# A change to a kernel

A Trainium2 kernel in raw Bass. Each change is traced through the code before it is run; then its result is given, and at the end why.

## The inputs

From the reference program:

~~~python
kernel_name = 'mk_cond_seq_d2_seqx_r4_0ed798'
~~~

The reference program's inputs, by name, type and shape:

~~~text
x: float32 [8, 512, 256]
itok_B_0_15: int32 [8]
itok_B_34_63: int32 [8]
fside_Bx16xSxS_0: float32 [8, 16, 512, 512]
mask_Bx1xSxS_bk0: bool [8, 1, 512, 512]
L0_cond_down_W: float32 [64, 256]
L0_cond_down_b: float32 [64]
L0_cond_up_W: float32 [256, 64]
L0_cond_up_b: float32 [256]
L0_cond_expert_W: float32 [16, 64, 64]
L0_cond_expert_b: float32 [16, 64]
L0_cond_domain_emb: float32 [16, 64]
L0_cond_ln_gamma: float32 [256]
L0_cond_ln_beta: float32 [256]
L1_cond_W_ada: float32 [256, 512]
L1_cond_b_ada: float32 [512]
L1_cond_Wq: float32 [256, 256]
L1_cond_bq: float32 [256]
L1_cond_Wk: float32 [256, 256]
L1_cond_bk: float32 [256]
L1_cond_Wv: float32 [256, 256]
L1_cond_bv: float32 [256]
L1_cond_Wo: float32 [256, 256]
L1_cond_bo: float32 [256]
L1_cond_W1: float32 [256, 1024]
L1_cond_b1: float32 [1024]
L1_cond_W2: float32 [1024, 256]
L1_cond_b2: float32 [256]
L1_cond_g2: float32 [256]
L1_cond_beta2: float32 [256]
~~~

## The kernel

This version passes the check below. Parts that the changes do not touch are left out, as marked.

~~~python
from contextlib import ExitStack
import numpy as np
import concourse.bass as bass
from concourse import mybir
F32 = mybir.dt.float32
BF16 = mybir.dt.bfloat16
I32 = mybir.dt.int32
U8 = mybir.dt.uint8
ALU = mybir.AluOpType
ACT = mybir.ActivationFunctionType
P = 128
B, S, D = 8, 512, 256
H, HD = 16, 16
A, E = 64, 16
F = 1024
EPS = 1e-5
CH = 256
NCH = B * S // CH
CT = D // P
FT = F // P
GH = 4
NG = H // GH
TI = 2 * H
# ... lines 24 to 29 stand in the diff
BIG = 3.0e38
K_SLOTS = 5
DVE_MOVES = (9, 11, 12, 14, 16, 18, 21, 24, 25, 26, 28)
LAST_DVE_MOVES = DVE_MOVES + (30,)
RUNS = [(0, 3, 1), (48, 3, 2), (96, 2, 0)]
PE_AT = dict(up=0.3, v=(1.0, 2.0), q=(8.6, 10.0), xt1=12.6, k=(15.6, 16.3), down=(24.3, 25.3),
             pv=(13.6, 21.6, 29.6, 5.6), spread=(22.3, 6.3))
ACT_AT = dict(q=(11.0, 12.3), widen=(18.3, 2.3), spread=(23.6, 7.0), k=(17.0, 18.0), xT1=14.0, gelu=26.6)
DVE_AT = dict(x1=1.6, st0=2.3, mv0=2.6, v=3.0, n1=4.0, n2=6.3, st1=7.0, mv1=7.6, m1=8.3, m2=10.6, q=(11.6, 13.0),
              k=(17.6, 18.6), recip=(17.6, 1.6), ctx=(24.6, 8.6))
SP_AT = dict(tail=1.0, x=3.0, q=13.6, stack=(17.0, 19.0, 26.0), mask=12.0, mod=12.3, xt=27.0, k=19.6,
             keys=(20.3, 22.0, 27.0))
POOL_AT = dict(rs0=6, rs1=8, xs=10, mask=16, rs2=16)
# ... lines 43 to 49 stand in the diff
TWO_PI = 2 * np.pi
C1 = 6.28125
C2 = float(np.round((TWO_PI - C1) * 2**21) / 2**21)
C3 = float(TWO_PI - C1 - C2)
MAGIC = 1.5 * 2.0**23
PI_IN = 3.1415925
def stages(i):
    return dict(attn=0 <= i < NCH, prev=1 <= i <= NCH, nxt=0 <= i + 1 < NCH, pre=0 <= i + 2 < NCH,
                qv=0 <= i + 1 < NCH, down=i % 2 == 1 and 0 <= i + 3 < NCH)
def mid_at(m):
    at = MID
    if m == NCH - 2:
        at = dict(wo=(10.0, 10.3), x2=11.6, st2=12.3, mv2=13.3, copy=14.0, hn=16.0, ht=17.3)
    if m == NCH - 1:
        at = dict(wo=(9.6, 10.0), x2=10.3, st2=10.6, mv2=11.0, copy=11.3, hn=12.0, ht=12.3)
    return absolute(at, m + 1)
def ffn_at(f):
    at, i = dict(FFN, hT=FFN["hT"] - TI), f + 2
    if f == NCH - 3:
        at = dict(at, w1=(0.3, 1.0, 2.0, 3.0, 5.0, 5.3, 10.6, 11.0), tanh=(2.3, 4.3, 7.0, 12.3),
                  gate=(3.3, 5.3, 8.0, 13.3), w2=(5.6, 8.0, 12.0, 15.3, 16.0, 16.6, 17.0, 18.0), out=19.3, store=20.0)
    if f == NCH - 2:
        i = f + 1
        at = dict(hT=18.3, w1=(19.0, 20.0, 20.3, 21.0, 24.0, 24.6, 25.0, 26.0), tanh=(21.3, 22.3, 25.6, 27.3),
                  gate=(22.3, 23.3, 26.3, 28.0), w2=(26.6, 27.0, 28.0, 29.0, 29.3, 29.6, 30.3, 31.3), out=32.3,
                  store=33.0)
    if f == NCH - 1:
        i = f + 1
        at = dict(hT=13.0, w1=(14.0, 14.3, 14.6, 15.0, 15.3, 15.6, 16.0, 16.3), tanh=(14.6, 15.3, 16.0, 16.6),
                  gate=(15.0, 15.6, 16.3, 17.0), w2=(17.3, 17.6, 18.0, 18.3, 18.6, 19.0, 19.3, 19.6), out=20.0,
                  store=21.0)
# ... lines 81 to 84 left out
def wait(eng, sem, value):
    if value <= 0:
        return
    eng.wait_ge(sem, value)
# ... lines 89 to 105 left out
def build(nc, x, x_t, t_tok, e_tok, bias, mask, downT, upT, up_b, experts, gamma, beta,
# ... lines 107 to 116 left out
    q_rows = q_d.rearrange("c m n (d e) t -> c m (n d) e t", e=8)
    k_rows = k_d.rearrange("c m n (d e) t -> c m (n d) e t", e=8)
    emb_d = dram("emb_rows", (B, 2 * D), F32)
    with ExitStack() as ctx:
# ... lines 121 to 126 left out
        ident = sb("ident", [P, P])
        down_w = sb("down_w", [P, CT, A])
        fold = sb("fold", [A + 1, B, D])
        wq_s = sb("wq_s", [P, CT, D])
        wk_s = sb("wk_s", [P, CT, D])
        wv_s = sb("wv_s", [P, CT, D])
        wo_s = sb("wo_s", [P, CT, D])
        w1_s = sb("w1_s", [P, CT, F])
        w2_s = sb("w2_s", [P, FT, D])
        gamma_r = sb("gamma_r", [P, D])
        beta_r = sb("beta_r", [P, D])
        bo_r = sb("bo_r", [P, D])
        bv_r = sb("bv_r", [P, D])
        b2_r = sb("b2_r", [P, D])
        vec = sb("vec", [P, 18])
# ... lines 142 to 146 left out
        stq = sb("stq", [P, H, CH], BF16)
        stk = sb("stk", [P, 2, H, CH], BF16)
# ... lines 149 to 158 left out
        qb = sb("qb", [P, 3, 2 * CH], BF16)
        kb = [sb(f"kb{n}", [P, 3, 2 * CH], BF16) for n in range(2)]
# ... lines 161 to 165 left out
        sums = sb("sums", [P, 2, H])
# ... lines 167 to 188 left out
        ew_t = pt0[0:A + 1, 2144:2144 + B * (A + 1)].rearrange("p (b o) -> p b o", b=B)
        ada_r = pt0[:, 2688:3200]
        emb_s = pt0[0:B, 3200:3712]
        sm = pt0[:, 3712:3968].rearrange("p (k n) -> p k n", n=2 * B)
# ... lines 193 to 195 left out
        b1_diag = spare[:, 0:F].rearrange("p (f n) -> p f n", n=P)
# ... lines 197 to 199 left out
        sc = [ps("sc0"), ps("sc1")]
        tp = [ps("tp0"), ps("tp1")]
        pv = ps("pv")
        la, lb, lc = ps("la"), ps("lb"), ps("lc")
        def norm_bank(a):
            return sc[0] if a == 1 else la
        def q_bank(c):
            return tp[0] if c == 0 else lb
        def v_bank(c):
            return tp[1] if c == 0 else lb
# ... lines 210 to 217 stand in the diff
            return hn if a == 1 else xm
        def w1_bank(f, p):
            banks = {NCH - 1: (lc, sc[0], sc[1], tp[0]), NCH - 2: (lc, lb, lc, lb), NCH - 3: (lc, lb, lc, lc)}
            return banks.get(f, (lc, lc, lc, lc))[p]
        def w1_fix_bank(half):
            return (lc, la)[half]
        def inverse_bank(ri):
            return sc[0] if ri == 2 * NCH - 1 else pv
        def tanh_of(f, p):
            return mask_f[:, p % 2, :] if f == NCH - 1 else th[:, :]
        names = """
            vec_in down_in ada_in up_in norm_in k_w_in q_w_in v_w_in b2_in wo_in ffn_w_in expert0_in experts_in
            idx_ready setup_act setup_chain eff0 eff emb_sum emb_ready emb_out turned0 turned spread0
            spread fold_sum folded scaled w1_parts p_w1_sums a_w1_scaled d_w1 mask_in mask_ready masked
            sc_ready smax probs pt_ready copied_v copied_a pv_done x_in x1_in xt_in p_down
# ... lines 233 to 239 stand in the diff
        stk_in = [sem(f"stk_in{g}") for g in range(NG)]
        k_out = [[sem(f"k_out{e}{m}") for m in range(2)] for e in range(2)]
        q0_out = sem("q0_out")
        block = ctx.enter_context(nc.Block())
        @block.sync
        def _(sp):
            def load(sem_name, pairs):
                for dst, src in pairs:
                    sp.dma_start(dst, src).then_inc(s[sem_name], 16)
            def load_bias(n):
                wait(sp, s["pt_ready"], 2 * (n - NB) + 2)
                i, hh = n // H, n % H
                sp.dma_start(bias_s[:, n % NB, :, :], bias_v[(i // 2) * H + head_of(hh), i % 2]
                             ).then_inc(bias_in[n % NB], 16)
            def load_mask(i):
                wait(sp, s["mask_ready"], i)
                sp.dma_start(mask_raw[:, :, :], mask_v[i // 2, i % 2]).then_inc(s["mask_in"], 16)
            def store_queries(c):
                sp.wait_ge(s["d_q"], c + 1)
# ... lines 259 to 261 left out
            def store_keys(c):
                sp.wait_ge(s["d_k"], c + 1)
# ... lines 264 to 269 left out
            def store_early_keys(c, m):
                if m == 0:
                    sp.wait_ge(s["half_lo"], c + 1)
                else:
                    sp.wait_ge(s["d_k"], c + 1)
                cols = slice(m * CH, (m + 1) * CH)
                sp.dma_start(k_d[c, m, 0:3].rearrange("n p t -> p n t"), kb[c][:, :, cols]).then_inc(k_out[c % 2][m], 16)
                sp.dma_start(k_d[c, m, 3:5].rearrange("n p t -> p n t"), kb[c][:, 0:2, cols]).then_inc(k_out[c % 2][m], 16)
            def load_queries(i, g):
                wait(sp, s["sc_ready"], TI * (i - 1) + TG * (g + 1))
                sp.wait_ge(s["q_out"], 32 * (i + 1))
                if i == 0:
                    sp.wait_ge(q0_out, 16)
                for row, parts, _ in RUNS:
                    n = parts * HD
                    sp.dma_start(stq[row:row + n, GH * g:GH * g + GH, :],
                                 q_rows[i, g % 2, 0:n, GH * (g // 2):GH * (g // 2) + GH, :]).then_inc(stq_in[g], 16)
            def load_half_keys(b, g, e):
                wait(sp, s["sc_ready"], TI * (2 * b - 1) + TG * (g + 1))
                sp.wait_ge(k_out[e][g % 2], 32 * (b + 1))
                for row, parts, k0 in RUNS:
                    n = parts * HD
                    sp.dma_start(stk[row:row + n, e, GH * g:GH * g + GH, :],
                                 k_rows[2 * b + e, g % 2, k0 * HD:k0 * HD + n, GH * (g // 2):GH * (g // 2) + GH, :]
                                 ).then_inc(stk_in[g], 16)
# ... lines 295 to 297 left out
            def load_x(a):
                wait(sp, s["d_x1"], 1 if a == 2 else a if a > 2 else 0)
                if a == 1:
                    sp.dma_start(outb[:, :].rearrange("p (j n) -> p j n", j=2), x_v[a]).then_inc(s["x1_in"], 16)
                else:
                    sp.dma_start(xin[:, :, :], x_v[a]).then_inc(s["x_in"], 16)
            def load_xt(b):
                wait(sp, s["p_down"], b)
                sp.dma_start(xT[:, :, :], xt_v[b]).then_inc(s["xt_in"], 16)
            def load_mod(b):
                sp.wait_ge(s["emb_out"], 16)
                sp.wait_ge(s["d_xm"], 2 * b)
                sp.dma_start(mod[:, :], emb_d[b:b + 1].to_broadcast([P, 2 * D])).then_inc(s["mod_in"], 16)
# ... lines 311 to 318 left out
            sp.wait_ge(s["idx_ready"], 1)
            load_expert(0, "expert0_in")
            load_x(0)
            load_x(1)
            load("ada_in", [(w_ada_s, w_ada.rearrange("(c p) n -> p c n", p=P)),
                            (ada_r, b_ada.to_broadcast([P, 2 * D]))])
            for b in range(1, B):
                load_expert(b, "experts_in")
            load_xt(1)
# ... lines 328 to 355 stand in the diff
                def steps(t, at):
# ... lines 357 to 362 stand in the diff
                            load_keys(i // 2, NG - 1)
                    if pre and a + 1 < NCH and t == AT["x"]:
                        load_x(a + 1)
                    if qv and t == AT["q"]:
                        store_queries(c)
                    if nxt and t in AT["stack"]:
                        load_queries(i + 1, AT["stack"].index(t))
# ... lines 370 to 379 left out
                    for f in range(max(0, i - 2), min(i, NCH)):
                        if at == ffn_at(f)["store"]:
                            sp.wait_ge(s["d_out"], f + 1)
                            sp.dma_start(out_v[f], outb[:, :].rearrange("p (j n) -> p j n", j=2)
                                         ).then_inc(s["out_out"], 16)
# ... lines 385 to 387 left out
            sp.wait_ge(s["out_out"], 16 * NCH)
        @block.gpsimd
        def _(pool):
            count = [0]
            def link(ins):
                count[0] += 1
# ... lines 394 to 399 stand in the diff
                n = H * i + hh
                pool.wait_ge(bias_in[n % NB], 16 * (n // NB + 1))
                pool.wait_ge(s["mask_ready"], i + 1)
                tile = bias_s[:, n % NB, :, :]
                pool.tensor_tensor(tile, mask_f[:, :, :], tile, ALU.subtract).then_inc(s["masked"], 1)
            def convert_mask(i):
                pool.wait_ge(s["mask_in"], 16 * (i + 1))
                wait(pool, s["masked"], H * i)
# ... lines 408 to 421 left out
            def residual(a):
                pool.wait_ge(s["d_xm"], a + 1)
                wait(pool, s["d_x2"], a - XR + 1)
                if a == 0:
                    pool.wait_ge(s["v_w_in"], 48)
                pool.tensor_tensor(xs[:, a % XR, :, :], rows_out(a)[:, :, :],
                                   bo_r[:, :].unsqueeze(1).to_broadcast([P, 2, D]), ALU.add).then_inc(s["g_xs"], 1)
            ok, bad = sm[:, 2, 0:B], sm[:, 3, 0:B]
            def effective(b0, b1):
# ... lines 431 to 436 left out
                link(pool.tensor_tensor(ew_fin[:, b0:b1, :], ident[0:A, 0:A].unsqueeze(1).to_broadcast([A, n, A]),
                                        badb, ALU.mult))
                pool.tensor_tensor(ew_t[0:A, b0:b1, A], ew_all[:, b0:b1, A], ew_all[:, b0:b1, A + 1], ALU.add
                                   ).then_inc(s["eff"], 1)
                pool.tensor_tensor(ew_fin[:, b0:b1, :], ew_fin[:, b0:b1, :], ew_all[:, b0:b1, 0:A], ALU.add
                                   ).then_inc(s["eff"], 1)
            inverse0(0)
            inverse0(1)
            effective(1, B)
# ... lines 446 to 455 stand in the diff
                for hh in range(H + 1):
                    if pre and hh == AT["rs0"]:
                        inverse0(a)
                    if pre and hh == AT["rs1"]:
                        inverse1(a)
                    if pre and hh == AT["xs"]:
                        residual(a)
                    if nxt and hh == AT["mask"]:
                        convert_mask(i + 1)
                    if i > 0 and hh == (9 if i == NCH - 1 else AT["rs2"]):
                        pool.wait_ge(s["d_mv2"], m + 1)
                        wait(pool, s["d_hn"], m)
                        rsqrt(mv2[:, :, 1], rs2[:, :]).then_inc(s["g_rs2"], 1)
                        pool.wait_ge(s["a_x2"], m + 1)
                        pool.wait_ge(s["b2_in"], 16)
# ... lines 471 to 477 stand in the diff
        def _(pe):
            def transposes(dst, src, done):
                for ct in range(CT):
                    for j in range(2):
                        last = pe.transpose(dst[:, ct * CH + j * P:ct * CH + (j + 1) * P],
                                            src[:, j, ct * P:(ct + 1) * P], ident[:, :])
                last.then_inc(s[done], 1)
            def adapter_down(b, ct):
                if ct == 0:
                    pe.wait_ge(s["xt_in"], 16 * (b + 1))
                    wait(pe, s["a_gelu"], b)
                last = pe.matmul(lc[0:A, :], down_w[:, ct, :], xT[:, ct, :], start=(ct == 0), stop=(ct == CT - 1))
                if ct == CT - 1:
                    last.then_inc(s["p_down"], 1)
            def adapter_up(a):
                pe.wait_ge(s["a_gelu"], a // 2 + 1)
# ... lines 494 to 520 left out
            def first_embedding():
                pe.wait_ge(s["ada_in"], 32)
                pe.wait_ge(s["emb0_ready"], 1)
                for j in range(2):
                    last = pe.matmul(lb[:, :], emb0[:, j, :], w_ada_s[:, j, :], start=(j == 0), stop=(j == 1))
                last.then_inc(s["emb0_sum"], 1)
            def embedding():
                pe.wait_ge(s["ada_in"], 32)
                pe.wait_ge(s["emb0_ready"], 1)
# ... lines 530 to 533 left out
            def turn_experts(b0, b1, done):
                for b in range(b0, b1):
                    last = pe.transpose(pv[0:A, b * A:(b + 1) * A], ew_fin[:, b, :], ident[0:A, 0:A])
                last.then_inc(s[done], 1)
            def early_parts(m):
                for what, w, c in (("k0", wk_s, 0), ("k1", wk_s, 1), ("q0", wq_s, 0)):
                    if m == 0 and what == "k0":
# ... lines 541 to 551 stand in the diff
                    if m == 0:
# ... lines 553 to 558 stand in the diff
            pe.wait_ge(s["down_in"], 16)
            adapter_down(0, 0)
            adapter_down(0, 1)
            pe.wait_ge(s["eff0"], 1)
            turn_experts(0, 1, "turned0")
            pe.wait_ge(s["up_in"], 32)
            pe.wait_ge(s["spread0"], 1)
            fold_expert(0, tp[1], 0).then_inc(s["fold_sum"], 1)
            pe.wait_ge(s["folded"], 1)
            adapter_up(0)
# ... lines 569 to 574 stand in the diff
            fold_expert(1, tp[1], 1)
            for b in range(2, 4):
                fold_expert(b, sc[1], b % 2)
# ... lines 578 to 583 stand in the diff
            turn_rows(0)
# ... lines 585 to 598 stand in the diff
                def norm_steps(t):
                    if pre and t == AT["up"]:
                        wait(pe, s["a_xt1"], a)
                        wait(pe, s["d_out"], i - 2)
# ... lines 603 to 625 left out
                def shift_sums(half):
                    cols = slice(half * 512, (half + 1) * 512)
                    if half == 0:
                        pe.wait_ge(s["w1_parts"], 1)
                        pe.wait_ge(s["ffn_w_in"], 32)
                        pe.wait_ge(s["a_gelu"], 2)
# ... lines 632 to 639 left out
                def ffn_steps(f, at):
                    when = ffn_at(f)
                    if at in when["w1"]:
                        ft = when["w1"].index(at)
                        p = ft // 2
                        if ft == 0:
                            pe.wait_ge(s["a_hT"], f + 1)
                            pe.wait_ge(s["a_gelu"], min(B, 2 + i // 2))
                        if ft % 2 == 0 and w1_bank(f, p) is lc:
                            wait(pe, s["d_act"], 4 * f + (p - 1 if p > 1 and w1_bank(f, p - 1) is lb else p))
# ... lines 650 to 659 left out
                    if at in when["w2"]:
                        k = when["w2"].index(at)
                        j = k // 4
                        if k == 0:
                            pe.wait_ge(s["a_xt1"], min(i + 3, NCH))
                            wait(pe, s["d_out"], f)
# ... lines 666 to 668 left out
                        rows = la[:, j * D:(j + 1) * D]
# ... lines 670 to 672 left out
                        if k == 7:
                            last.then_inc(s["p_w2"], 1)
# ... lines 675 to 716 left out
                def steps(t, at):
# ... lines 718 to 724 left out
                    for g in range(NG):
                        if (prev if g == NG - 1 else attn) and t == AT["pv"][g]:
                            weigh(g)
                    for r in range(2):
                        if (prev if r else attn) and t == (4.0 if i == NCH else AT["spread"][r]):
                            spread_inverses(r)
# ... lines 731 to 738 stand in the diff
                def turn(n):
                    pe.wait_ge(s["probs"], n + 1)
                    wait(pe, s["copied_a" if on_act(n - 2) else "copied_v"], moved(n - 1, on_act(n - 2)))
                    for kt in range(KT):
                        last = pe.transpose(tp[n % 2][:, kt * P:(kt + 1) * P],
                                            bias_s[:, n // 2 % NB, n % 2, kt * P:(kt + 1) * P], ident[:, :])
                    last.then_inc(s["pt_ready"], 1)
                if i == 1:
                    pe.wait_ge(s["wo_in"], 16)
# ... lines 748 to 756 left out
        def _(act):
            def adapter_gelu(b):
                act.wait_ge(s["p_down"], b + 1)
                wait(act, s["p_up"], 2 * b)
                act.activation(h2[0:A, :], lc[0:A, :], ACT.Gelu, bias=vec[0:A, VEC["down_b"]:VEC["down_b"] + 1]
                               ).then_inc(s["a_gelu"], 1)
# ... lines 763 to 768 left out
            def queries(c, part):
# ... lines 770 to 776 left out
                else:
                    act.wait_ge(s["d_qr"], c + 1)
                    act.copy(qb[:, 1, :], q_bank(c)[:, :]).then_inc(s["a_q1"], 1)
            def keys(c, part):
# ... lines 781 to 789 left out
                else:
                    act.wait_ge(s["d_kr"], c + 1)
                    act.copy(kb[c % 2][:, 1, :], k_bank(c)[:, :]).then_inc(s["a_k1"], 1)
            def early_part(what, m, part):
                bank = early_bank(what, m)[:, 0:CH]
                dst = (qb if what == "q0" else kb[int(what[1])])[:, part, m * CH:(m + 1) * CH]
                u = ("k0", "k1", "q0").index(what) + 1
                if part == 0:
                    bias = nbq[:, m:m + 1] if what == "q0" else vec[:, VEC["bk"] + m:VEC["bk"] + m + 1]
                    if m == 0:
                        act.wait_ge(s["half_p"], u)
                        act.activation(dst, bank, ACT.Identity, bias=bias).then_inc(s["half_hi"], 1)
                    elif what == "q0":
                        act.wait_ge(s["p_q"], 1)
                        act.activation(dst, bank, ACT.Identity, bias=bias).then_inc(s["a_q0"], 1)
                    else:
                        act.wait_ge(s["p_k"], u)
                        act.activation(dst, bank, ACT.Identity, bias=bias).then_inc(s["a_k0"], 1)
                elif m == 0:
                    act.wait_ge(s["half_rest"], u)
                    act.copy(dst, bank).then_inc(s["half_mid"], 1)
                elif what == "q0":
                    act.wait_ge(s["d_qr"], 1)
                    act.copy(dst, bank).then_inc(s["a_q1"], 1)
                else:
                    act.wait_ge(s["d_kr"], u)
                    act.copy(dst, bank).then_inc(s["a_k1"], 1)
# ... lines 817 to 838 stand in the diff
            act.copy(fold[:, 4:6, :].rearrange("p b d -> p (b d)"), lb[0:A + 1, :])
            act.copy(fold[:, 6:8, :].rearrange("p b d -> p (b d)"), lc[0:A + 1, :]).then_inc(s["folded"], 1)
            copy_rows(0)
            copy_rows(1)
            early_part("k0", 0, 0)
            early_part("k1", 0, 0)
            early_part("k0", 0, 1)
            early_part("q0", 0, 0)
            early_part("k1", 0, 1)
            early_part("k0", 1, 0)
# ... lines 849 to 868 stand in the diff
                def norm_steps(t):
                    if qv and t in AT["q"]:
                        queries(c, AT["q"].index(t))
                    if pre and t in AT["k"]:
                        keys(a, AT["k"].index(t))
# ... lines 874 to 890 left out
                def mid_steps(m, at):
                    if at == mid_at(m)["copy"]:
                        act.wait_ge(s["d_mv2"], m + 1)
                        wait(act, s["d_out"], m - 1)
                        act.copy(x2s[m % 2][:, :], lb[:, :]).then_inc(s["a_x2"], 1)
                def steps(t, at):
                    norm_steps(t)
                    if i == 1 and t in W1_AT["scale"]:
                        ct = W1_AT["scale"].index(t)
                        act.wait_ge(s["p_w1_sums"], 2)
                        act.activation(w1_s[:, ct, :], w1_s[:, ct, :], ACT.Identity,
                                       scale=vec[:, VEC["g2"] + ct:VEC["g2"] + ct + 1]).then_inc(s["a_w1_scaled"], 1)
# ... lines 903 to 906 left out
                    for r in range(2):
                        if (prev if r else attn) and t == AT["widen"][r]:
# ... lines 909 to 911 left out
                            act.copy(rwide[:, :, :].rearrange("p j (h d) -> p j h d", d=HD),
                                     rinv[:, :, :].unsqueeze(3).to_broadcast([P, 2, 8, HD])).then_inc(s["a_wide"], 1)
                        if (prev if r else attn) and t == (4.3 if i == NCH else AT["spread"][r]):
# ... lines 915 to 917 left out
                            act.copy(rin[:, :], inverse_bank(ri)[:, CH:2 * CH]).then_inc(s["a_rin"], 1)
                def soften(t):
                    hh, j = t // 2, t % 2
# ... lines 921 to 924 left out
                    act.activation(tile, tile, ACT.Exp, bias=mx[:, t:t + 1], scale=-1.0,
                                   accum_out=sums[:, j, head_of(hh):head_of(hh) + 1]).then_inc(s["probs"], 1)
                def move(n):
                    act.wait_ge(s["pt_ready"], n + 1)
                    wait(act, s["pv_done"], n // TG - 1)
                    act.copy(pT[n // TG % 2][:, n // 2 % GH, :, (n % 2) * P:(n % 2 + 1) * P],
                             tp[n % 2][:, :].rearrange("p (k q) -> p k q", k=KT)).then_inc(s["copied_a"], 1)
# ... lines 932 to 937 left out
        def _(dve):
            counts = dict(setup_chain=0, pre_chain=0, mid_chain=0)
            def step(chain, ins):
                counts[chain] += 1
                ins.then_inc(s[chain], 1)
# ... lines 943 to 955 left out
            def angles():
                tf, q0, hi, lo, r, q1 = (sm[:, k, 0:B] for k in range(4, 10))
# ... lines 958 to 967 left out
            def turns_of_angles():
# ... lines 969 to 979 left out
                dve.tensor_scalar(sm[:, 11, :], arg, -PI_IN, PI_IN, ALU.max, ALU.min).then_inc(s["idx_ready"], 1)
            def gate_embedding():
# ... lines 982 to 988 left out
                last.then_inc(s["emb0_ready"], 1)
# ... lines 990 to 999 left out
            def modulation():
# ... lines 1001 to 1003 left out
                dve.tensor_tensor(emb_s[:, D:2 * D], tp[0][0:B, D:2 * D], ada_r[0:B, D:2 * D], ALU.add
                                  ).then_inc(s["emb_ready"], 1)
            def first_modulation():
                dve.wait_ge(s["emb0_sum"], 1)
# ... lines 1008 to 1010 left out
                dve.tensor_tensor(mod[:, D:2 * D], lb[:, D:2 * D], ada_r[:, D:2 * D], ALU.add).then_inc(s["mod_in"], 1)
            def shift_parts():
                su(dve.memset(ones, 1.0))
                su(dve.tensor_tensor(shift_c, vec[:, VEC["beta2"]:VEC["beta2"] + CT], vec[:, VEC["g2"]:VEC["g2"] + CT],
                                     ALU.subtract))
                for ct in range(CT):
                    su(dve.tensor_scalar(shift_w[:, ct, :], ones, shift_c[:, ct:ct + 1], None, ALU.mult))
            def row_stats(chain, rows, stats):
                after(chain)
                for j in range(2):
                    ins = dve.bn_stats(stats[:, j, :], rows[:, j * D:(j + 1) * D])
# ... lines 1022 to 1068 left out
            def shift(a):
# ... lines 1070 to 1075 left out
                scaled(norm_bank(a), lambda j: dst[:, j, :], lambda j: rs1[a % 2][:, j:j + 1],
                       ALU.mult, mod[:, D:2 * D], ALU.add).then_inc(s["d_xm"], 1)
            def query_parts(c, part):
# ... lines 1079 to 1086 left out
                else:
                    dve.wait_ge(s["a_q1"], c + 1)
                    dve.tensor_tensor(qb[:, 2, :], bank[:, :], qb[:, 1, :], ALU.subtract).then_inc(s["d_q"], 1)
# ... lines 1090 to 1102 left out
            def early_rest(what, m):
# ... lines 1104 to 1106 left out
                if m == 0:
                    dve.wait_ge(s["half_hi"], u)
# ... lines 1109 to 1114 left out
                last.then_inc(s["half_rest" if m == 0 else "d_qr" if what == "q0" else "d_kr"], 1)
            def early_low(what, m):
                bank, u = early_bank(what, m)[:, 0:CH], ("k0", "k1", "q0").index(what) + 1
                b, cols = qb if what == "q0" else kb[int(what[1])], slice(m * CH, (m + 1) * CH)
                if m == 0:
                    dve.wait_ge(s["half_mid"], u)
                elif what == "q0":
                    dve.wait_ge(s["a_q1"], 1)
                else:
# ... lines 1124 to 1135 stand in the diff
                                  bv_r[:, :].rearrange("p (h d) -> p h d", d=HD).unsqueeze(1).to_broadcast(
                                      [P, 2, H, HD]), ALU.add).then_inc(s["d_v"], 1)
            su(dve.memset(h2[A:A + 1, :], 1.0))
            su(dve.memset(ew_t[A:A + 1, :, 0:A], 0.0))
            su(dve.memset(ew_t[A:A + 1, :, A:A + 1], 1.0))
            dve.wait_ge(s["vec_in"], 64)
# ... lines 1142 to 1148 left out
            dve.tensor_copy(ew_t[0:A, 0, 0:A], pv[0:A, 0:A]).then_inc(s["spread0"], 1)
            dve.wait_ge(s["fold_sum"], 1)
            dve.tensor_copy(fold[:, 0, :], tp[1][0:A + 1, 0:D]).then_inc(s["folded"], 1)
# ... lines 1152 to 1172 left out
            early_rest("k0", 0)
            early_rest("k1", 0)
            early_low("k0", 0)
            early_rest("q0", 0)
            early_low("k1", 0)
            early_rest("k0", 1)
# ... lines 1179 to 1194 stand in the diff
                def norm_steps(t):
                    if pre and t == AT["x1"]:
                        add_residual(a)
                    if pre and t == AT["st0"]:
# ... lines 1199 to 1219 left out
                def mid_steps(m, at):
# ... lines 1221 to 1226 left out
                    if at == when["st2"]:
                        dve.wait_ge(s["d_x2"], m + 1)
                        row_stats("mid_chain", lb, st2)
                    if at == when["mv2"]:
                        mean_var("mid_chain", st2, mv2, "d_mv2")
                    if at == when["hn"]:
                        dve.wait_ge(s["g_rs2"], m + 1)
                        dve.wait_ge(s["a_x2"], m + 1)
                        wait(dve, s["p_ht"], m)
                        for j in range(2):
# ... lines 1237 to 1242 stand in the diff
                        cols = slice(half * 512, (half + 1) * 512)
                        dve.wait_ge(s["p_w1_sums"], half + 1)
                        dve.wait_ge(s["a_w1_scaled"], 2)
                        for ct in range(CT):
                            last = dve.scalar_tensor_tensor(out=w1_s[:, ct, cols], in0=w1_fix_bank(half)[:, :],
                                                            scalar=1.0 / D, in1=w1_s[:, ct, cols], op0=ALU.mult,
                                                            op1=ALU.add)
                        last.then_inc(s["d_w1"], 1)
                def ffn_steps(f, at):
                    when = ffn_at(f)
                    if at in when["gate"]:
                        p = when["gate"].index(at)
                        dve.wait_ge(s["a_th"], 4 * f + p + 1)
                        wait(dve, s["p_w2"], f)
                        dve.scalar_tensor_tensor(out=act_s[:, 2 * p:2 * p + 2, :].rearrange("p c n -> p (c n)"),
                                                 in0=tanh_of(f, p), scalar=1.0, in1=w1_bank(f, p)[:, :], op0=ALU.add,
                                                 op1=ALU.mult).then_inc(s["d_act"], 1)
                    if at == when["out"]:
                        dve.wait_ge(s["p_w2"], f + 1)
                        dve.wait_ge(s["g_x2"], f + 1)
                        wait(dve, s["out_out"], 16 * f)
                        dve.scalar_tensor_tensor(out=outb[:, :], in0=la[:, :], scalar=0.5, in1=x2s[f % 2][:, :],
                                                 op0=ALU.mult, op1=ALU.add).then_inc(s["d_out"], 1)
                def invert_sums(r):
# ... lines 1267 to 1269 left out
                    dve.reciprocal(rinv[:, :, :], sums[:, :, 8 * r:8 * r + 8]).then_inc(s["d_recip"], 1)
                def divide(r):
                    ri = 2 * (i - r) + r
                    dve.wait_ge(s["pv_done"], 2 * ri + 2)
                    dve.wait_ge(s["a_rin"], ri + 1)
                    wait(dve, s["p_wo"], i - r)
# ... lines 1276 to 1281 stand in the diff
                        if (prev if r else attn) and t == AT["recip"][r]:
                            invert_sums(r)
                        if (prev if r else attn) and t == AT["ctx"][r]:
                            divide(r)
# ... lines 1286 to 1289 left out
                def find_max(t):
                    n = H * i + t // 2
                    dve.wait_ge(s["sc_ready"], TI * i + t + 1)
# ... lines 1293 to 1298 left out
                def move(n):
                    dve.wait_ge(s["pt_ready"], n + 1)
                    wait(dve, s["pv_done"], n // TG - 1)
                    dve.tensor_copy(pT[n // TG % 2][:, n // 2 % GH, :, (n % 2) * P:(n % 2 + 1) * P],
                                    tp[n % 2][:, :].rearrange("p (k q) -> p k q", k=KT)).then_inc(s["copied_v"], 1)
# ... lines 1304 to 1362 left out
~~~

## The check

Each version is built for the chip and then run in the instruction-level simulator with its race detector on. The run must end, and the outputs must be finite and agree with the reference within bounds. A version can fail by a data race, a semaphore race, a deadlock, NaN or inf, wrong values, a read of memory that it has not written, or a refusal by the build. The simulator fills memory that was never written with NaN and refuses most reads of bytes that still belong to an earlier tile. The race detector takes semaphore waits and drains, with what follows from them, as order. Queue order serves between TensorE's matmuls and transposes, except in the row-tile case below; on another engine it does not order a compute instruction's write after an earlier compute instruction's read, whatever the distance. It also counts as data races, when nothing orders them, two engines on one PSUM bank and 32-partition quadrant, reads included; two matmuls from different row tiles of one tiling mode into one bank and quadrant; and two Pool instructions in which different Q7 cores both read or both write the same 16 partitions, the cores being counted from each operand's start partition. A wait on an engine's compute instruction covers its earlier compute instructions. Most reads of SBUF or PSUM bytes last written under another tensor's name are refused, padding included.

## Change 1, to the kernel above

~~~diff
--- before.py
+++ after.py
@@ -24,6 +24,7 @@
 TG = 2 * GH
 KT = S // P
 LAG = 3
+PARTS = dict(q=(0, 1, 2, 0, 1, 2, 0, 1), k=(1, 2, 0, 2, 0, 1, 0, 1))
 NB = 8
 XR = 4
 MASKED = 1e30
@@ -43,7 +44,7 @@
 MID = dict(wo=(21.0, 21.6), x2=22.6, st2=23.6, mv2=24.3, copy=25.0, hn=27.0, ht=28.6)
 FFN = dict(hT=30.0, w1=(3.0, 4.0, 8.0, 9.0, 13.0, 13.6, 17.6, 18.3), tanh=(5.0, 9.6, 14.3, 19.0),
            gate=(6.0, 10.3, 15.3, 19.6), w2=(19.0, 20.0, 23.6, 24.6, 25.6, 26.0, 27.0, 28.0), out=29.6, store=31.0)
-W1_AT = dict(sums=(18.0, 19.0), scale=(20.3, 21.3), lift=(22.0, 23.0))
+W1_AT = dict(parts=(19.0, 20.3, 21.0), sums=(18.0, 19.0), scale=(20.3, 21.3), lift=(22.0, 23.0))
 GATE = 1.702 / 2
 LAST = NCH
 VEC = {"bq": 0, "bk": 2, "g2": 4, "beta2": 6, "b1": 8, "down_b": 16, "freq": 17}
@@ -210,8 +211,24 @@
         def k_bank(c):
             return sc[1] if c == 1 else lb
         def early_bank(what, m):
-            return {("k0", 0): lb, ("k1", 0): sc[1], ("q0", 0): tp[0],
-                    ("k0", 1): la, ("k1", 1): sc[0], ("q0", 1): pv}[what, m]
+            return {("k0", 0): tp[0], ("k1", 0): pv, ("q0", 0): tp[1],
+                    ("k0", 1): la, ("k1", 1): sc[0], ("q0", 1): tp[0]}[what, m]
+        def pick(what, part, h):
+            at = slice(P * (part % 2), P * (part % 2 + 1))
+            if what == "k":
+                return stk[:, 0, 12 + h, at] if part < 2 else stk[:, 1, 12 + h, 0:P]
+            return stq[:, 12 + h, at] if part < 2 else stk[:, 1, 12 + h, P:2 * P]
+        def picks(what, part):
+            at = slice(P * (part % 2), P * (part % 2 + 1))
+            if what == "k":
+                tile = stk[:, 0, 12:16, at] if part < 2 else stk[:, 1, 12:16, 0:P]
+            else:
+                tile = stq[:, 12:16, at] if part < 2 else stk[:, 1, 12:16, P:2 * P]
+            return tile.rearrange("p h (s d) -> p h s d", d=HD)
+        def stack_bank(what, h):
+            if what == "k":
+                return (lb, lc)[h % 2][:, :]
+            return (sc[1], pv)[h % 2][:, CH * (h // 2):CH * (h // 2 + 1)]
         def rows_in(a):
             return outb[:, :] if a == 1 else xin[:, :, :].rearrange("p j n -> p (j n)")
         def rows_out(a):
@@ -233,7 +250,7 @@
             a_gelu p_up d_x1 d_mv0 g_rs0 mod_in d_mv1 g_rs1 d_xm p_xt1 a_xt1 p_q p_k a_q0 a_q1 a_k0 a_k1
             d_qr d_kr d_q d_k p_v d_v g_xs q_out pre_chain mid_chain pool_chain
             d_recip a_wide p_rin a_rin d_ctx p_wo d_x2 a_x2 d_mv2 g_rs2 d_hn p_ht a_hT g_x2 p_w1 a_th d_act
-            p_w2 d_out out_out eff_parts emb0_ready emb0_sum half_p half_hi half_rest half_mid half_lo""".split()
+            p_w2 d_out out_out eff_parts emb0_ready emb0_sum half_p half_hi half_rest half_mid half_lo picks_ready p_stack a_stack d_stack""".split()
         s = {n: sem(n) for n in names}
         bias_in = [sem(f"bias_in{n}") for n in range(NB)]
         stq_in = [sem(f"stq_in{g}") for g in range(NG)]
@@ -328,28 +345,24 @@
             load_mask(0)
             for n in range(4):
                 load_bias(n)
+            load("wo_in", [(wo_s[:, :, :], wo.rearrange("(c p) n -> p c n", p=P))])
+            for n in range(4, NB):
+                load_bias(n)
+            load_x(2)
+            load("b2_in", [(b2_r[:, :], b2.to_broadcast([P, D]))])
+            load("ffn_w_in", [(w1_s[:, :, :], w1.rearrange("(c p) n -> p c n", p=P)),
+                             (w2_s[:, :, :], w2.rearrange("(c p) n -> p c n", p=P))])
             sp.wait_ge(s["emb_ready"], 1)
             load("emb_out", [(emb_d, emb_s)])
             store_early_keys(0, 0)
             store_early_keys(1, 0)
-            load_half_keys(0, 0, 0)
-            load_half_keys(0, 0, 1)
-            load_x(2)
             store_early_keys(0, 1)
             store_early_keys(1, 1)
             load_keys(0, 1)
             load_queries(0, 1)
             load_mod(1)
-            load_bias(4)
-            load_bias(5)
             load_keys(0, 2)
             load_queries(0, 2)
-            load("b2_in", [(b2_r[:, :], b2.to_broadcast([P, D]))])
-            load_bias(6)
-            load_bias(7)
-            load("wo_in", [(wo_s[:, :, :], wo.rearrange("(c p) n -> p c n", p=P))])
-            load("ffn_w_in", [(w1_s[:, :, :], w1.rearrange("(c p) n -> p c n", p=P)),
-                             (w2_s[:, :, :], w2.rearrange("(c p) n -> p c n", p=P))])
             def body(i, attn, prev, nxt, pre, qv, down):
                 a, c = i + 2, i + 1
                 AT = SP_AT
@@ -357,6 +370,8 @@
                     n = H * i + int(t) // 2 + 5
                     if t % 2 == 0 and NB <= n < NCH * H:
                         load_bias(n)
+                    if i == 0 and t == AT["tail"]:
+                        sp.wait_ge(s["sc_ready"], 1)
                     if attn and t == AT["tail"]:
                         load_queries(i, NG - 1)
                         if i % 2 == 0:
@@ -394,6 +409,14 @@
                 ins.then_inc(s["pool_chain"], 1)
                 pool.wait_ge(s["pool_chain"], count[0])
             link(pool.memset(powc[:, :], -0.5))
+            link(pool.memset(stq[:, 12:16, :], 0.0))
+            link(pool.memset(stk[:, :, 12:16, :], 0.0))
+            pool.wait_ge(s["vec_in"], 64)
+            rows = ident[:, :].rearrange("p (d e) -> p e d", e=8)[:, 0:GH, :]
+            for what in ("k", "q"):
+                for slot in range(8):
+                    ins = pool.tensor_copy(picks(what, PARTS[what][slot])[:, :, slot, :], rows)
+            ins.then_inc(s["picks_ready"], 1)
             for b in range(2):
                 link(pool.memset(v_all[b][:, :, :], 0.0))
             def mask_head(i, hh):
@@ -446,10 +469,12 @@
             convert_mask(0)
             inverse1(0)
             inverse1(1)
-            mask_head(0, 0)
-            mask_head(0, 1)
+            for hh in range(3):
+                mask_head(0, hh)
             residual(0)
             residual(1)
+            for hh in range(3, NB):
+                mask_head(0, hh)
             def body(i, attn, prev, nxt, pre, qv, down):
                 a, m = i + 2, i - 1
                 AT = POOL_AT
@@ -471,7 +496,7 @@
                         rows = x2s[m % 2][:, :].rearrange("p (j n) -> p j n", j=2)
                         pool.tensor_tensor(rows, rows, b2_r[:, :].unsqueeze(1).to_broadcast([P, 2, D]), ALU.add
                                            ).then_inc(s["g_x2"], 1)
-                    if attn and hh < H and H * i + hh > 1:
+                    if attn and hh < H and H * i + hh >= NB:
                         mask_head(i, hh)
             each_iteration(body)
         @block.tensor
@@ -541,11 +566,13 @@
                         pe.wait_ge(s["k_w_in"], 16)
                         pe.wait_ge(s["a_xt1"], 1)
                         pe.wait_ge(s["folded"], 2)
+                        pe.wait_ge(s["emb_ready"], 1)
                     if m == 0 and what == "k1":
                         pe.wait_ge(s["a_xt1"], 2)
                     if m == 0 and what == "q0":
                         pe.wait_ge(s["scaled"], 1)
-                        pe.wait_ge(s["emb_ready"], 1)
+                    if m == 1 and what == "q0":
+                        pe.wait_ge(s["half_lo"], 1)
                     for ct in range(CT):
                         last = pe.matmul(early_bank(what, m)[:, 0:CH], w[:, ct, m * P:(m + 1) * P],
                                          xT1[c][:, ct, :], start=(ct == 0), stop=(ct == CT - 1))
@@ -553,6 +580,15 @@
                         last.then_inc(s["half_p"], 1)
                     else:
                         last.then_inc(s["p_q" if what == "q0" else "p_k"], 1)
+            def stack(h):
+                for c in range(2):
+                    for part in range(3):
+                        pe.matmul(stack_bank("k", h)[:, c * CH:(c + 1) * CH], pick("k", part, h),
+                                  kb[c][:, part, 0:CH], start=(part == 0), stop=(part == 2))
+                for part in range(3):
+                    last = pe.matmul(stack_bank("q", h), pick("q", part, h), qb[:, part, 0:CH],
+                                     start=(part == 0), stop=(part == 2))
+                last.then_inc(s["p_stack"], 1)
             def fold_expert(b, bank, j):
                 return pe.matmul(bank[0:A + 1, j * D:(j + 1) * D], ew_t[:, b, :], up_w, start=True, stop=True)
             pe.wait_ge(s["vec_in"], 64)
@@ -569,6 +605,8 @@
             adapter_up(1)
             first_embedding()
             embedding()
+            adapter_down(1, 0)
+            adapter_down(1, 1)
             pe.wait_ge(s["eff"], 2)
             turn_experts(1, B, "turned")
             pe.wait_ge(s["spread"], 1)
@@ -578,6 +616,7 @@
             pe.wait_ge(s["mod_in"], 1)
             for b in range(4, 6):
                 fold_expert(b, lb, b % 2)
+            pe.wait_ge(s["a_gelu"], 2)
             for b in range(6, 8):
                 last = fold_expert(b, lc, b % 2)
             last.then_inc(s["fold_sum"], 1)
@@ -585,14 +624,22 @@
             turn_rows(1)
             early_parts(0)
             early_parts(1)
+            pe.wait_ge(s["picks_ready"], 1)
+            pe.wait_ge(s["half_lo"], 3)
+            stack(0)
+            stack(1)
             pe.wait_ge(s["v_w_in"], 48)
             values(0, 0)
             values(0, 1)
-            adapter_down(1, 0)
-            adapter_down(1, 1)
+            for h in range(2, GH):
+                pe.wait_ge(s["a_stack"], h - 1)
+                pe.wait_ge(s["d_stack"], h - 1)
+                stack(h)
             pe.wait_ge(s["d_k"], 2)
             pe.wait_ge(s["d_q"], 1)
             pe.wait_ge(s["d_v"], 1)
+            pe.wait_ge(s["a_stack"], GH)
+            pe.wait_ge(s["d_stack"], GH)
             def body(i, attn, prev, nxt, pre, qv, down):
                 a, c = i + 2, i + 1
                 AT = PE_AT
@@ -731,8 +778,9 @@
                 def score(t):
                     hh, j = t // 2, t % 2
                     if t % TG == 0:
-                        pe.wait_ge(stq_in[hh // GH], 48 * (i + 1))
-                        pe.wait_ge(stk_in[hh // GH], 96 * (i // 2 + 1))
+                        g = hh // GH
+                        wait(pe, stq_in[g], 48 * (i + (1 if g else 0)))
+                        wait(pe, stk_in[g], 96 * (i // 2 + (1 if g else 0)))
                     wait(pe, s["smax"], TI * i + t - 1)
                     pe.matmul(sc[t % 2][:, :].rearrange("p (e k) -> p e k", e=2), stq[:, hh, j * P:(j + 1) * P],
                               stk[:, :, hh, :], start=True, stop=True).then_inc(s["sc_ready"], 1)
@@ -817,22 +865,31 @@
             def load(sem_name, pairs):
                 for dst, src in pairs:
                     act.dma_start(dst, src).then_inc(s[sem_name], 16)
+            def move_stack(what, h):
+                act.wait_ge(s["p_stack"], h + 1)
+                if what == "k":
+                    ins = act.copy(stk[:, :, h, :], stack_bank("k", h).rearrange("p (c t) -> p c t", c=2))
+                else:
+                    ins = act.copy(stq[:, h, :], stack_bank("q", h))
+                ins.then_inc(s["a_stack"], 1)
             act.wait_ge(s["vec_in"], 64)
             load("norm_in", [(gamma_r[:, :], gamma.to_broadcast([P, D])), (beta_r[:, :], beta.to_broadcast([P, D]))])
-            load("k_w_in", [(wk_s[:, :, :], wk.rearrange("(c p) n -> p c n", p=P))])
-            load("q_w_in", [(wq_s[:, :, :], wq.rearrange("(c p) n -> p c n", p=P))])
-            load("v_w_in", [(wv_s[:, :, :], wv.rearrange("(c p) n -> p c n", p=P)),
-                            (bo_r[:, :], bo.to_broadcast([P, D])), (bv_r[:, :], bv.to_broadcast([P, D]))])
             adapter_gelu(0)
             act.wait_ge(s["idx_ready"], 2)
             act.activation(sm[:, 12, :], sm[:, 11, :], ACT.Sin).then_inc(s["setup_act"], 1)
             act.wait_ge(s["setup_act"], 1)
             act.activation(sm[:, 13, :], sm[:, 12, :], ACT.Exp, scale=-1.0).then_inc(s["setup_act"], 1)
-            act.wait_ge(s["turned"], 1)
-            act.copy(ew_t[0:A, 1:B, 0:A], pv[0:A, A:B * A].rearrange("p (b o) -> p b o", o=A)).then_inc(s["spread"], 1)
+            load("k_w_in", [(wk_s[:, :, :], wk.rearrange("(c p) n -> p c n", p=P))])
+            load("q_w_in", [(wq_s[:, :, :], wq.rearrange("(c p) n -> p c n", p=P))])
+            load("v_w_in", [(wv_s[:, :, :], wv.rearrange("(c p) n -> p c n", p=P)),
+                            (bo_r[:, :], bo.to_broadcast([P, D])), (bv_r[:, :], bv.to_broadcast([P, D]))])
             act.wait_ge(s["q_w_in"], 16)
             wqf = wq_s[:, :, :].rearrange("p c n -> p (c n)")
             act.activation(wqf, wqf, ACT.Identity, scale=-0.25).then_inc(s["scaled"], 1)
+            adapter_gelu(1)
+            act.wait_ge(s["turned"], 1)
+            act.copy(ew_t[0:A, 1:B, 0:A], pv[0:A, A:B * A].rearrange("p (b o) -> p b o", o=A)).then_inc(s["spread"], 1)
+            act.activation(sm[:, 13, :], sm[:, 12, :], ACT.Exp, scale=-1.0)
             act.wait_ge(s["fold_sum"], 2)
             act.copy(fold[:, 1, :], tp[1][0:A + 1, D:2 * D])
             act.copy(fold[:, 2:4, :].rearrange("p b d -> p (b d)"), sc[1][0:A + 1, :])
@@ -849,20 +906,18 @@
             early_part("q0", 0, 1)
             early_part("k1", 1, 0)
             early_part("k0", 1, 1)
+            move_stack("k", 0)
+            early_part("q0", 1, 0)
+            early_part("k1", 1, 1)
+            move_stack("q", 1)
+            early_part("q0", 1, 1)
+            move_stack("k", 2)
+            move_stack("q", 3)
             act.wait_ge(s["half_lo"], 3)
             act.dma_start(q_d[0, 0].rearrange("n p t -> p n t"), qb[:, :, 0:CH]).then_inc(q0_out, 16)
-            early_part("q0", 1, 0)
-            early_part("k1", 1, 1)
-            early_part("q0", 1, 1)
             act.wait_ge(s["d_q"], 1)
             for n in (slice(0, 2), slice(2, 3)):
                 act.dma_start(q_d[0, 1, n].rearrange("n p t -> p n t"), qb[:, n, CH:2 * CH]).then_inc(s["q_out"], 16)
-            act.wait_ge(q0_out, 16)
-            for row, parts, _ in RUNS:
-                act.dma_start(stq[row:row + parts * HD, 0:GH, :], q_rows[0, 0, 0:parts * HD, 0:GH, :]
-                              ).then_inc(stq_in[0], 16)
-            adapter_gelu(1)
-            act.activation(sm[:, 13, :], sm[:, 12, :], ACT.Exp, scale=-1.0)
             def body(i, attn, prev, nxt, pre, qv, down):
                 a, c = i + 2, i + 1
                 AT = ACT_AT
@@ -1124,12 +1179,19 @@
                     dve.wait_ge(s["a_k1"], u)
                 dve.tensor_tensor(b[:, 2, cols], bank, b[:, 1, cols], ALU.subtract
                                   ).then_inc(s["half_lo" if m == 0 else "d_q" if what == "q0" else "d_k"], 1)
+            def move_stack(what, h):
+                dve.wait_ge(s["p_stack"], h + 1)
+                if what == "k":
+                    ins = dve.tensor_copy(stk[:, :, h, :], stack_bank("k", h).rearrange("p (c t) -> p c t", c=2))
+                else:
+                    ins = dve.tensor_copy(stq[:, h, :], stack_bank("q", h))
+                ins.then_inc(s["d_stack"], 1)
             def values(c):
                 b = c // 2
                 dve.wait_ge(s["p_v"], c + 1)
                 wait(dve, s["pv_done"], 2 * NG * (b - 1))
                 if c == 0:
-                    dve.wait_ge(s["pool_chain"], 3)
+                    dve.wait_ge(s["pool_chain"], 5)
                 dst = v_all[b % 2][:, 2 * (c % 2):2 * (c % 2) + 2, HD:].rearrange("p j (h e) -> p j h e", e=2 * HD)
                 dve.tensor_tensor(dst[:, :, :, 0:HD],
                                   v_bank(c)[:, :].rearrange("p (j h d) -> p j h d", j=2, d=HD),
@@ -1179,16 +1241,15 @@
             early_low("q0", 0)
             early_rest("k1", 1)
             early_low("k0", 1)
+            move_stack("q", 0)
             early_rest("q0", 1)
             early_low("k1", 1)
+            move_stack("k", 1)
             early_low("q0", 1)
+            move_stack("q", 2)
+            move_stack("k", 3)
             dve.wait_ge(s["v_w_in"], 48)
             values(0)
-            shift_parts()
-            for ft in range(FT):
-                ins = dve.tensor_scalar(b1_diag[:, ft, :], ident[:, :], vec[:, VEC["b1"] + ft:VEC["b1"] + ft + 1],
-                                        None, ALU.mult)
-            ins.then_inc(s["w1_parts"], 1)
             def body(i, attn, prev, nxt, pre, qv, down):
                 a, c = i + 2, i + 1
                 AT = DVE_AT
@@ -1237,6 +1298,16 @@
                             last = dve.tensor_scalar(hn[:, j, :], lb[:, j * D:(j + 1) * D], mv2[:, j, 0:1],
                                                      rs2[:, j:j + 1], ALU.subtract, ALU.mult)
                         last.then_inc(s["d_hn"], 1)
+                def w1_parts(t):
+                    if t == W1_AT["parts"][0]:
+                        shift_parts()
+                    if t in W1_AT["parts"][1:]:
+                        half = W1_AT["parts"].index(t) - 1
+                        for ft in range(4 * half, 4 * half + 4):
+                            ins = dve.tensor_scalar(b1_diag[:, ft, :], ident[:, :],
+                                                    vec[:, VEC["b1"] + ft:VEC["b1"] + ft + 1], None, ALU.mult)
+                        if half == 1:
+                            ins.then_inc(s["w1_parts"], 1)
                 def w1_steps(t):
                     if t in W1_AT["lift"]:
                         half = W1_AT["lift"].index(t)
@@ -1276,6 +1347,8 @@
                     dve.tensor_tensor(ctxn[:, r, :], pv[:, 0:CH], rin[:, :], ALU.mult).then_inc(s["d_ctx"], 1)
                 def steps(t, at):
                     norm_steps(t)
+                    if i == 0:
+                        w1_parts(t)
                     if i == 1:
                         w1_steps(t)
                     for r in range(2):
~~~

### Trace

1. Hunks in order.
- `PARTS` is added, and `W1_AT` gains `parts`.
- `early_bank` changes: k0/0 to tp[0], k1/0 to pv, q0/0 to tp[1], q0/1 to tp[0]. `pick`, `picks` and `stack_bank` are new, using stq/stk heads 12:16 and lb, lc, sc[1], pv.
- Four semaphores are added: picks_ready, p_stack, a_stack, d_stack.
- SP: weight and bias loads move earlier, the group 0 key loads go, and a wait on `sc_ready` 1 is added at tail.
- Pool: memsets of heads 12:16, sixteen pick copies, and masks for heads 0..7 in the setup.
- PE: `stack`, an earlier `adapter_down(1)`, and new waits. `score` expects one group 0 load fewer.
- ACT: loads reordered, `adapter_gelu(1)` and a second Exp earlier, `move_stack`; the `q0_out` wait and the stq loads are removed.
- DVE: `move_stack`, `pool_chain` 5, and `w1_parts` moved into i=0.

2. Do the picks rebuild the old layout? RUNS gives q rows parts 0,1,2 / 0,1,2 / 0,1, which equals `PARTS["q"]`. For keys, `store_early_keys` puts parts 0,1,2 in slots 0..2 and 0,1 in slots 3,4. Start 1 gives 1,2,0; start 2 gives 2,0,1; start 0 gives 0,1. That equals `PARTS["k"]`. Channel p = 8d+e, and `rows` is ident[p, 8d+e] for e in 0:4, so column 16·slot+d of pick h takes channel 8d+h. Each copy is [128,4,16] on both sides. A product with 0/1 picks yields exactly one bf16 value in fp32, so the move back to bf16 is exact.

3. Who writes the pick bytes first? The memsets of stq[:,12:16] and stk[:,:,12:16] go through `link`, which waits for completion. The copies follow after `vec_in` 64, the wait PE also makes before using ident. All start at partition 0, so each Q7 core stays on its own 16 partitions. The last copy increments `picks_ready`, and PE waits for it. `pool_chain` reaches powc 1, stq 2, stk 3, v_all 4 and 5, so DVE's wait of 5 is right.

4. Early banks. tp[0] held the embedding sums; `emb_ready` is now awaited at k0. tp[1] and pv held folds and turned experts; k0 waits `folded` 2, which ACT raises after its pv and tp[1] copies, and DVE's copy raised the first count. q0/1 reuses tp[0] after k0/0: `half_lo` 1 is DVE's `early_low("k0", 0)`, the first of three. values(0) writes tp[1] after `half_lo` 3, so q0/0 has been drained.

5. Stack banks. `stack(0)` writes lb and sc[1][0:256]; `stack(1)` writes lc and pv[0:256]. pv held k1/0, finished by `half_lo` 3. lb and lc held folds copied before `folded` 2. `stack(2)` needs lb read (a_stack 1 is k 0) and sc[1] read (d_stack 1 is q 0). `stack(3)` needs lc (d_stack 2 is k 1) and pv (a_stack 2 is q 1). The counts are `h - 1` = 1, 2: exact. Each accumulation group in a bank ends before the next `start`; the Trainium skill's PSUM page says `start`'s first_mm clears bits rather than data, so the c=0 half survives the c=1 group.

6. Is there a cycle? ACT waits p_stack 1 after `early_part("k0",1,1)`. PE reaches stack(0) needing half_lo 3, whose ACT halves precede. DVE's q 0 needs p_stack 1; ACT's k1/1 part 1 needs d_kr 2, issued by DVE before its move. ACT's q0/1 part 1 needs d_qr, which DVE issues after move q 0. Stack(2) needs only first moves and `v_w_in`. Everything drains to a_stack 4 and d_stack 4.

7. `adapter_down(1)` moved: `load_xt(1)` waits p_down 1 and precedes these SP waits. `adapter_gelu(1)` wants p_up 2, and both `adapter_up` calls precede it on PE. PE's folds into lc wait a_gelu 2, so ACT's read of lc is finished. No loop appears.

8. The second Exp now writes sm[:,13] earlier. Could DVE still be reading it in `gate_embedding`? ACT has passed p_down 2; PE issued that after waiting `emb0_ready` and after its embedding matmuls. That covers the gate's reads.

9. Group 3 overwrites the picks. SP waits `sc_ready` 1 before `load_queries(0, 3)` and the keys of group 3; the first score follows all stacks on PE. `score` with g=0 waits 48·i and 96·(i//2): at i=0 none, and PE already waited a_stack and d_stack 4; at i=1, 48 from `load_queries(1, 0)`; at i=2, 96. These match the loads left. The later load of group 0 waits sc_ready for its last score.

10. The removed `act.wait_ge(q0_out, 16)`: can ACT overwrite qb[:, :, 0:CH] in i=0 while the store still reads it? `q_out` counts only the second half. SP's `load_queries(0, 1)` waits q0_out 16, then raises stq_in[1]. PE waits stq_in[1] ≥ 48 at score 8, and query projection parts sit at 8.6 and 10.0. The new queries come out of that projection, so ACT's write at 11.0 that consumes it is behind the store. The wait inside `queries` is in omitted lines, though the neighbouring early version uses p_q. The stack reads of qb and kb are covered by p_stack 4 on both movers.

11. Pool masks 0..7 need bias 0..7, now loaded before SP's emb_ready wait, with no slot reuse since `2*(n-NB)+2` ≤ 0. The body takes n ≥ 8, so `masked` stays in sequence. `load_x(2)` waits d_x1 1, which needs nothing SP issues later.

12. Earlier wo, w1, w2 loads: these are tensors of their own; whether setup views overlay them stands in omitted lines. `w1_parts` at i=0: b1_diag formerly survived all of i=0, so its bytes have no other writer there. The place of `ones` and `shift_c` is omitted. PE reads only after `w1_parts` in i=1, t=18.

13. The riskiest new access is the qb overwrite after the dropped `q0_out` wait; SP's wait in `load_queries`, carried by stq_in[1] through PE, orders it. No printed line yields a fault, so the forecast is a pass, with hidden overlays the leftover doubt.

Verdict before the run: it passes the check (chance of passing: 77 in 100).

### Result

The version passed the check. It also gave the right result on a Trainium2 chip.

## Why change 1 passed

A near version failed with a data race:

~~~text
PsumBankConflict: PSUM bank conflict (core 0): PE WRITE(tp0) and the earlier DVE READ(tp0) both use PSUM bank 2, partitions 0-31, and nothing orders them: the earlier instruction is DVE instruction #78 and engine PE is only synchronized with DVE instructions through #76.
Prior Instruction I-12880 : DVE TensorTensor out=[dt.float32@pT0_set+3456:[[4096, 8], [1, 256]]] in=[dt.float32@tp0_set+256:[[512, 8], [1, 256]], dt.float32@pT0_set+2944:[[4096, 8], [1, 256]]] op=AluOpType.add  update:S[emb_ready]++1
[cut]
~~~

From that version to this one:

~~~diff
--- before.py
+++ after.py
@@ -567,9 +567,11 @@
                         pe.wait_ge(s["a_xt1"], 1)
                         pe.wait_ge(s["folded"], 2)
+                        pe.wait_ge(s["emb_ready"], 1)
                     if m == 0 and what == "k1":
                         pe.wait_ge(s["a_xt1"], 2)
                     if m == 0 and what == "q0":
                         pe.wait_ge(s["scaled"], 1)
-                        pe.wait_ge(s["emb_ready"], 1)
+                    if m == 1 and what == "q0":
+                        pe.wait_ge(s["half_lo"], 1)
                     for ct in range(CT):
                         last = pe.matmul(early_bank(what, m)[:, 0:CH], w[:, ct, m * P:(m + 1) * P],
~~~

The new `early_bank` moves `("k0", 0)` to `tp[0]`, a bank that still holds the embedding sums when the queue reaches `early_parts(0)`. DVE reads those sums in `modulation`, whose last add raises `emb_ready`. In the kernel before the change, `("q0", 0)` was the first early user of `tp[0]`, so `pe.wait_ge(s["emb_ready"], 1)` under `q0` protected it.

k0 comes before q0 in the loop. The near version kept that wait under `q0`, so the k0 matmul could write `tp[0]` first. The message says this: PE WRITE(tp0) against a DVE read of `tp0_set+256` whose update is `emb_ready`, with PE synchronized only through #76 and the read at #78. That the write is k0's matmul is likely; the message does not print it. The passing version puts the wait under `k0`, ahead of the matmul.

`tp[0]` is reused once more by `("q0", 1)`. There `half_lo` 1, raised by `early_low("k0", 0)`, the last read of k0's half, orders the write. A version lacking only that wait is not run.

The rule comes from the message, and the Trainium skill's PSUM page agrees: two engines on one bank and quadrant need ordering, whichever columns they touch.

The trace in hindsight. Step 4 decided it: it names `tp[0]` as holder of the embedding sums, `emb_ready` awaited at k0, and `half_lo` 1 for the second use. Recounted: the third `half_lo` is `early_low("q0", 0)`; `a_stack` and `d_stack` each reach 4; `pool_chain` reaches 5 after the second `v_all` memset. Step 13 named the `qb` overwrite as riskiest, while the near run broke at the bank of step 4.

Steps 8, 10 and 12 leaned on left-out lines: the gate's reads of `sm`, the waits inside `queries`, and the place of `ones`, `shift_c` and any setup views. The pass settles those for the simulator, and the chip run gave the right result.

To carry over. When a change gives a PSUM bank to an earlier user on the same queue, check that the wait for the bank's previous reader stands before that new first write, and that each later reuse of the bank stands behind a wait that covers the reader before it.
